# A change to a kernel

A Trainium2 kernel in Tile. Each change is traced through the code before it is run; then its result is given, and at the end why.

## The inputs

From the reference program:

~~~python
kernel_name = 'mk_gnn_preln_d1_gnn_r8_719f78'
~~~

The reference program's inputs, by name, type and shape:

~~~text
x: float32 [12500, 128]
src: int32 [212500]
dst: int32 [212500]
edge_attr_128: float32 [212500, 128]
edge_weight1: float32 [212500, 1]
L0_gnn_Wq: float32 [128, 128]
L0_gnn_bq: float32 [128]
L0_gnn_Wk: float32 [128, 128]
L0_gnn_bk: float32 [128]
L0_gnn_Wv: float32 [128, 128]
L0_gnn_bv: float32 [128]
L0_gnn_Wo: float32 [128, 128]
L0_gnn_bo: float32 [128]
L0_gnn_lam: float32 []
~~~

## The kernel

This version passes the check below. Parts that the changes do not touch are left out, as marked.

~~~python
from contextlib import ExitStack
import concourse.bass as bass
import concourse.tile as tile
from concourse import mybir
from concourse._compat import with_exitstack
F32 = mybir.dt.float32
BF = mybir.dt.bfloat16
I32 = mybir.dt.int32
AF = mybir.ActivationFunctionType
ALU = mybir.AluOpType
AX = mybir.AxisListType
PSUM = bass.MemoryType.PSUM
# ... lines 13 to 20 left out
def general_path(ctx: ExitStack, tc: tile.TileContext, x, src, dst, edge_attr,
                              edge_weight, Wq, bq, Wk, bk, Wv, bv, Wo, bo, lam, out):
    nc = tc.nc
    N, F = x.shape
    E = src.shape[0]
    P = 128
    NH = -(-N // P)
    NREST = N - (NH - 1) * P
    NPART, NFIN = 14, 7
    assert F == P and NH % NPART == 0 and NH % NFIN == 0
    J = E // P
    EREST = E - J * P
    B = 4
    assert J % B == 0 and 0 < EREST < P
    C = 16
# ... lines 36 to 38 left out
    R = 32
    LOG, ATT, DST = 24, 24, 25
    consts = ctx.enter_context(tc.tile_pool(name="consts", bufs=1))
# ... lines 42 to 45 left out
    jp = consts.tile([P, P], I32, name="jp")
    nc.gpsimd.iota(jp, pattern=[[1, P]], base=0, channel_multiplier=-1)
    ident = consts.tile([P, P], F32, name="ident")
    nc.vector.tensor_scalar(ident, jp, 0.0, None, op0=ALU.is_equal)
    ident_b = consts.tile([P, P], BF, name="ident_b")
    nc.vector.tensor_copy(ident_b, ident)
    ident_hi = consts.tile([P, P], BF, name="ident_hi")
    nc.vector.tensor_scalar(ident_hi, ident, float(P), None, op0=ALU.mult)
# ... lines 54 to 67 left out
    end = consts.tile([P, NH], F32, name="end")
# ... lines 69 to 83 left out
    nc.sync.dma_start(bqv[:, 1, :], bv[None, :])
    for b in range(B):
        nc.sync.dma_start(bk_row[:, b, :], bk[None, :])
        nc.sync.dma_start(bo_row[:, b, :], bo[None, :])
    with tc.tile_pool(name="wload", bufs=2) as wload, \
            tc.tile_pool(name="wps", bufs=2, space=PSUM) as wps:
        for w, to in ((Wq, wqv[:, 0, :]), (Wv, wqv[:, 1, :]), (Wk, wk), (Wo, wo)):
            w_in = wload.tile([P, F], F32, name="w_in")
            nc.sync.dma_start(w_in, w)
            w_ps = wps.tile([P, F], F32, name="w_ps")
            nc.tensor.transpose(w_ps, w_in, ident)
# ... lines 95 to 99 left out
    src_i = edges.tile([P, J + 1], I32, name="src_i")
    dst_i = edges.tile([P, J + 1], I32, name="dst_i")
# ... lines 102 to 105 left out
    with tc.tile_pool(name="prep", bufs=1) as prep:
        nc.vector.memset(dst_i[:, J:], 0)
        per_edge(dst, dst_i)
        part = prep.tile([P, J + 1], I32, name="part")
# ... lines 110 to 112 left out
        part = prep.tile([P, J + 1], I32, name="part2")
        nc.vector.tensor_single_scalar(part, dst_i, 7, op=ALU.logical_shift_right)
        nc.vector.tensor_copy(hi_b, part)
        per_edge(src, src_i)
        weight = prep.tile([P, J + 1], F32, name="weight")
        nc.vector.memset(weight[:, J:], 1.0)
        per_edge(edge_weight.rearrange("e o -> (e o)"), weight)
        lam_sb = prep.tile([P, 1], F32, name="lam_sb")
        nc.sync.dma_start(lam_sb, lam[None, :].to_broadcast([P, 1]))
        nc.gpsimd.tensor_tensor(att, weight, lam_sb.to_broadcast([P, J + 1]), op=ALU.pow)
        blank = prep.tile([P, C * R], F32, name="blank")
        nc.vector.memset(blank, 0.0)
        nc.sync.dma_start(ordered[4 * Q - SB:, :].rearrange("(p c) r -> p (c r)", p=P), blank)
# ... lines 126 to 135 left out
    with tc.tile_pool(name="node", bufs=2) as node, \
            tc.tile_pool(name="node_ps", bufs=2, space=PSUM) as node_ps, \
            tc.tile_pool(name="hist", bufs=4) as hist, \
            tc.tile_pool(name="hist_ps", bufs=1, space=PSUM) as hist_ps:
        for lo in range(0, NH, NPART):
# ... lines 141 to 149 left out
            for i in range(NPART):
# ... lines 151 to 154 left out
                nc.tensor.transpose(h_ps, h, ident)
# ... lines 156 to 176 left out
        before = hist.tile([P, 1], F32, name="before", bufs=1)
        nc.vector.tensor_copy(before, before_ps)
        nc.vector.tensor_scalar(end, upto, before, None, op0=ALU.add)
        nc.vector.tensor_sub(start, end, degree)
    def to_rows(pool, at, shape, name):
        p = shape[0]
        a = pool.tile([P] + shape[1:], I32, name=name + "_a")
        b = pool.tile([P] + shape[1:], I32, name=name + "_b")
        c = pool.tile([P] + shape[1:], I32, name=name + "_c")
# ... lines 186 to 192 left out
    with tc.tile_pool(name="work", bufs=3) as work, \
            tc.tile_pool(name="tables", bufs=3) as tables, \
            tc.tile_pool(name="edge_ps", bufs=1, space=PSUM) as edge_ps:
        whole = edge_attr[:J * P, :].rearrange("(p j) f -> p j f", p=P)
        table = start
        for j, nb, p in groups:
# ... lines 199 to 213 left out
            for b in range(nb):
# ... lines 215 to 217 left out
                nc.tensor.matmul(same_ps[:p, b, :p], lo_b[:p, j + b:j + b + 1].to_broadcast([p, p]),
                                 ident_b[:p, :p], start=True, stop=False)
                nc.tensor.matmul(same_ps[:p, b, :p], hi_b[:p, j + b:j + b + 1].to_broadcast([p, p]),
# ... lines 221 to 230 left out
                same = work.tile([P, P], F32, name="same", bufs=2)
# ... lines 232 to 240 left out
            place = work.tile([P, B], I32, name="place")
# ... lines 242 to 244 left out
            for b in range(nb):
                nc.tensor.transpose(eT_ps[:, b, :p], ea[:p, b, :], ident[:p, :p])
# ... lines 247 to 253 left out
            nc.vector.tensor_mul(prod[:p, :nb, 0:2, :], qq[:p, :nb, :, :],
                                 k_ps[:p, :nb, None, :].to_broadcast([p, nb, 2, F]))
# ... lines 256 to 261 left out
            nc.scalar.copy(line[:p, :nb, DST:],
                           dst_f[:p, j:j + nb, None].to_broadcast([p, nb, R - DST]))
# ... lines 264 to 271 left out
    NB = W // P
    lists = ordered.rearrange("(g s e c) r -> s e g (c r)", g=4, s=NS, e=P)
    kept = states.rearrange("(g s e c) r -> s e g c r", g=4, s=NS, e=P)
    with tc.tile_pool(name="scan", bufs=2) as scan, \
            tc.tile_pool(name="scan_ps", bufs=2, space=PSUM) as scan_ps, \
            tc.tile_pool(name="back_ps", bufs=2, space=PSUM) as back_ps:
        last_d, last_m, last_den, last_num = None, None, None, None
        for s in range(NS):
            ls = scan.tile([P, 4, C, R], F32, name="ls", bufs=3)
            nc.sync.dma_start(ls.rearrange("p g c r -> p g (c r)"), lists[s])
            for c0 in range(0, C, NB):
                logit = scan.tile([P, NB, 4 * R], F32, name="logit")
                weight = scan.tile([P, NB, 4 * R], F32, name="weight")
                node_id = scan.tile([P, NB, 4 * R], F32, name="node_id")
                for to, lo, n in ((logit, 0, R), (weight, ATT, 1), (node_id, DST, 1)):
                    nc.gpsimd.tensor_copy(
                        to.rearrange("p c (g r) -> p g c r", g=4),
                        ls[:, :, c0:c0 + NB, lo:lo + n].to_broadcast([P, 4, NB, R]))
# ... lines 290 to 292 left out
                for b in range(NB):
                    cols = slice(b * P, (b + 1) * P)
                    nc.tensor.transpose(l_ps[:, cols], logit[:, b, :], ident)
                    nc.tensor.transpose(a_ps[:, cols], weight[:, b, :], ident)
                    nc.tensor.transpose(d_ps[:, cols], node_id[:, b, :], ident)
# ... lines 298 to 330 left out
                for i, t in enumerate((m[:, 1:], den, num)):
                    t_ps = back_ps.tile([P, NB, 4, R], F32, name="t_ps")
                    for b in range(NB):
                        nc.tensor.transpose(t_ps[:, b].rearrange("p g r -> p (g r)"),
                                            t[:, b * P:(b + 1) * P], ident)
                    nc.scalar.copy(ts[:, :, :, i, :].rearrange("p g b r -> p b g r"), t_ps)
                nc.sync.dma_start(kept[s, :, :, c0:c0 + NB, :].rearrange("e g c r -> e g (c r)"),
                                  ts.rearrange("p g b i r -> p g (b i r)"))
    with tc.tile_pool(name="ends", bufs=1) as ends, \
            tc.tile_pool(name="fin", bufs=2) as fin, \
            tc.tile_pool(name="fin_ps", bufs=2, space=PSUM) as fin_ps:
        valid = ends.tile([P, 4, NH], F32, name="valid")
        pen = ends.tile([P, 4, NH], F32, name="pen")
        spot = ends.tile([P, 4, NH], I32, name="spot")
# ... lines 345 to 356 left out
        for lo in range(0, NH, NFIN):
# ... lines 358 to 365 left out
            for g in range(4):
                m_g = st[:, :, g, 0:LOG]
                nc.vector.tensor_add(m_g, m_g,
                                     pen[:, g, part, None].to_broadcast([P, NFIN, LOG]))
# ... lines 370 to 391 left out
            nc.vector.tensor_mul(score, score,
                                 some[:, part, None].to_broadcast([P, NFIN, HEADS]))
            h = fin.tile([P, NFIN, F], F32, name="h")
            nc.vector.tensor_mul(h.rearrange("p n (h d) -> p (n h) d", d=DIM),
                                 v_sb[:, part, :].rearrange("p n (h d) -> p (n h) d", d=DIM),
                                 score.rearrange("p n h -> p (n h)")[:, :, None]
                                 .to_broadcast([P, NFIN * HEADS, DIM]))
            y = fin.tile([P, NFIN, F], F32, name="y")
            for i in range(0, NFIN, B):
                nb = min(B, NFIN - i)
                h_ps = fin_ps.tile([P, B, P], F32, name="h_ps")
                for b in range(nb):
                    nc.tensor.transpose(h_ps[:, b, :], h[:, i + b, :], ident)
# ... lines 405 to 419 left out
@with_exitstack
def ordered_path(ctx: ExitStack, tc: tile.TileContext, flag, x, src, dst, edge_attr, edge_weight,
                 Wq, bq, Wk, bk, Wv, bv, Wo, bo, lam, out):
    nc = tc.nc
    N, F = x.shape
    E = src.shape[0]
    P = 128
    NI = -(-N // P)
    NP = P * NI
    BE, JN = 512, 4
    NB = -(-E // BE)
    S = 5
    T = (NB + S - 1) // S
    G = T - 1
    RB = 4
    RW = NB // RB
    RC = RB * BE
    EL = E - (NB - 1) * BE
    assert S * G + 1 == NB and NB % RB == 0 and EL % JN == 0
    W = 38
    K3 = 3 * W
    H3 = 3 * HEADS
    R = S * H3
    HEAD = 64
    NU, CU = NI // 2, 7
    CH = 2 * CU
    UN = 2 * P
    LAST = N // 2 - (NU - 1) * P
    assert NI % 2 == 0 and NU % CU == 0 and N % 2 == 0 and 96 <= LAST < P
    START, RATE, NEAR = round(G * BE * N / E), BE * N // E, 90
    PACE, CLOSE = BE * N / E, 60
    def parts_of(u):
        return [s for s in range(S)
                if (s == 0 or START * s - NEAR < UN * (u + 1))
                and (s == S - 1 or UN * u <= START * (s + 1) + NEAR)]
    def stored_at(u):
        of = parts_of(u)
        t = -(-(UN * (u + 1) + NEAR - START * of[0]) // RATE)
        return t + 2 if len(of) == 1 and t < T else None
    dram = ctx.enter_context(tc.tile_pool(name="dram", bufs=1, space=DRAM))
    q_table = dram.tile([NP, F], F32, name="q_table")
    q3_table = dram.tile([3 * NP, F], BF, name="q3_table")
    rel_d = dram.tile([NB, BE], BF, name="rel_d")
    base_d = dram.tile([NB], I32, name="base_d")
    far_d = dram.tile([NB * BE + JN], BF, name="far_d")
    sums = [dram.tile([NP, 2, 2 * H3], F32, name=f"sums{i}") for i in range(S)]
    consts = ctx.enter_context(tc.tile_pool(name="consts", bufs=1))
    jp = consts.tile([P, P], I32, name="jp")
    nc.gpsimd.iota(jp, pattern=[[1, P]], base=0, channel_multiplier=-1)
    ident = consts.tile([P, P], F32, name="ident")
    nc.vector.tensor_scalar(ident, jp, 0.0, None, op0=ALU.is_equal)
    third = consts.tile([P, 1], F32, name="third")
    threes = consts.tile([P, W], F32, name="threes")
    nc.gpsimd.iota(threes, pattern=[[3, W]], base=0, channel_multiplier=-1,
                   allow_small_or_imprecise_dtypes=True)
    blocks = consts.tile([RW, RB], F32, name="blocks")
    nc.gpsimd.iota(blocks, pattern=[[1, RB]], base=0, channel_multiplier=RB,
                   allow_small_or_imprecise_dtypes=True)
    nc.vector.tensor_scalar(threes, threes, 0.0, None, op0=ALU.is_le)
    nc.vector.tensor_reduce(third, threes, AX.X, ALU.add)
    before = consts.tile([P, 1], F32, name="before")
    nc.vector.tensor_scalar(before, third, -1.0, None, op0=ALU.mult)
    ones3 = consts.tile([3, P], BF, name="ones3")
    nc.vector.memset(ones3, 1.0)
    eps = consts.tile([P, 1], F32, name="eps")
    nc.vector.memset(eps, EPS)
    wq, wv, wk, wo = [consts.tile([P, F], F32, name=n) for n in ("wq", "wv", "wk", "wo")]
    b3 = consts.tile([3, 3, F], BF, name="b3")
    bv3, bk3, bo3 = [b3[:, i, None, :].to_broadcast([3, JN, F]) for i in range(3)]
    bq_all = consts.tile([P, F], F32, name="bq_all")
    inv = consts.tile([P, NI], F32, name="inv")
    shift = consts.tile([P, NI], F32, name="shift")
    blank = jp.bitcast(F32)[:, :2 * 2 * H3]
    src_i = consts.tile([P, NB, JN], I32, name="src_i")
    att_t = consts.tile([P, NB, JN], F32, name="att_t")
    K4 = 1 + S * JN
    shows = consts.tile([K4, JN, S, W], BF, name="shows")
    ends_t = [consts.tile([K4, P], BF, name=f"ends_t{i}") for i in range(2)]
    for to in ends_t:
        nc.vector.memset(to[0:1, :], 1.0)
# ... lines 500 to 506 stand in the diff
    edges = ctx.enter_context(ExitStack())
    gath = edges.enter_context(tc.tile_pool(name="gath", bufs=QQ))
    load = edges.enter_context(tc.tile_pool(name="load", bufs=2))
    pinned = {}
    def pin(inst):
        engine = str(inst.ins.engine)
        if engine in pinned:
            tc.add_manual_dep(inst.ins, pinned[engine], mybir.DependencyInfo(
                mybir.DependencyClass.NoSync, mybir.DependencyReason.DATA), reason="in order")
        pinned[engine] = inst.ins.name
        return inst
    def rows_in(to, t, q):
        top, cut = (RW - 1) * RC, 96
        pin(q.dma_start(to[0:cut, :], t[:cut * RC].rearrange("(r c) -> r c", c=RC)))
        pin(q.dma_start(to[cut:RW - 1, :], t[cut * RC:top].rearrange("(r c) -> r c", c=RC)))
        pin(q.dma_start(to[RW - 1:RW, :E - top], t[None, top:E]))
    qqs, st, eas, behind, base_v, places = {}, {}, {}, {}, {}, {}
    def block_rows(t):
        lo = t if t < G else t - 1
        return lo, slice(0, S * G) if t < G else slice(1, S * G + 1)
    def fetch(t):
        if t >= T:
            return
        far = load.tile([R, BE + 1], BF, name="far", bufs=4)
        lo = t * BE
        of = bass.AP(far_d.tensor, far_d.offset + lo, [[G * BE, S], [0, H3], [1, BE + 1]])
        pin(nc.sync.dma_start(far, of))
        _, base_v[t] = nc.values_load_multi_w_load_instructions(
            bases[0:1, t:t + (S - 1) * G + 1:G], engines=[mybir.EngineType.SP], min_val=0, max_val=N - 1,
            skip_runtime_bounds_check_because="the indices of nodes are below N")
        st[t] = dict(far=far)
    def fetch_places(t):
        if t >= G:
            return
        at, part = block_rows(t)
        relb = places[t] = load.tile([P, S, BE], BF, name="relb")
        pin(nc.sync.dma_start(relb, rel_d[part].rearrange("(s b) e -> s b e", b=G)
                              [None, :, at, :].to_broadcast([P, S, BE])))
    def fetch_rows(t, of=range(S)):
        if t >= G:
            return
        if 0 in of:
            st[t]["win"] = load.tile([K3, S, F], BF, name="win")
        for s in of:
            win = pin(nc.sync.dma_start(st[t]["win"][:, s, :],
                                        q3_table[bass.ds(base_v[t][s] * 3, K3), :]))
            apart(win, [term_stores[u] for u in units_of(s, t)])
    def units_of(s, t):
        at = PACE * (s * G + t)
        lo, hi = at - CLOSE, at + CLOSE + W
        return range(max(0, int(lo // UN)), min(NU - 1, int(hi // UN)) + 1)
    term_stores = {}
    def apart(inst, keep=()):
        tc.declare_no_dep(inst.ins, group="terms", keep=keep,
                          reason="rows of other nodes, as checked")
        tc.add_to_no_dep_group("terms", inst.ins)
    def put_terms(u, q3):
        put = pin(nc.sync.dma_start(
            q3_table[3 * u * UN:3 * (u + 1) * UN, :].rearrange("(p k) f -> p (k f)", k=6),
            q3.rearrange("p k t f -> p (k t f)")))
        apart(put)
        term_stores[u] = put.ins
    due_at = {}
    for t in range(G):
        for s in range(S):
            for u in units_of(s, t):
                due_at.setdefault(u, t)
    first_units = [u for u in sorted(due_at, key=lambda u: (due_at[u], u)) if due_at[u] < 5]
    other_units = [u for u in sorted(due_at, key=lambda u: (due_at[u], u)) if due_at[u] >= 5]
    def fetch_edges(t):
        if t < G:
            ea = eas[t] = load.tile([P, S, JN * F], F32, name="ea")
            pin(nc.sync.dma_start(
                ea, edge_attr[:end * BE, :].rearrange("(s b p j) f -> p s b (j f)", s=S, b=G, p=P)
                [:, :, t, :]))
    def gather(g, of=range(JN)):
        if g < end:
            if 0 in of:
                qqs[g] = gath.tile([P, JN, F], F32, name="qq")
            qq = qqs[g]
            s, t = g % S, g // S
            for j in of:
                at = raw_i[:, t, s, j:j + 1] if g < RAW else src_i[:, s * G + t, j:j + 1]
# ... lines 590 to 596 stand in the diff
                if (g - LOOK, j) in behind:
                    tc.add_manual_dep(rows.ins, behind[g - LOOK, j], mybir.DependencyInfo(
                        mybir.DependencyClass.Sync, mybir.DependencyReason.SCHED_ONLY),
                        reason="close behind the products")
    few, sums_of = {}, str(mybir.EngineType.DVE)
    def fetch_few():
        few["i"] = consts.tile([EL, 2], I32, name="few_i")
        for i, t in enumerate((src, dst)):
            pin(nc.sync.dma_start(few["i"][:, i:i + 1], t[end * BE:, None]))
    def gather_few():
        rows = gath.tile([P, JN, F], F32, name="qq")[:EL]
        few["q"], few["ea"] = rows[:, 0:2, :], rows[:, 2, :]
        pin(nc.sync.dma_start(few["ea"], edge_attr[end * BE:, :]))
        for i in range(2):
            pin(nc.gpsimd.indirect_dma_start(
                out=few["q"][:, i, :], out_offset=None, in_=q_table,
                in_offset=bass.IndirectOffsetOnAxis(ap=few["i"][:, i:i + 1], axis=0)))
    def units(t, lo, n, c):
        return t[lo * 2 * P:(lo + n) * 2 * P, :].rearrange("(u p k) c -> p u (k c)", p=P, k=2)
    def nodes_in(to, lo, n, q):
        to = to.rearrange("p (u k) f -> p u (k f)", k=2)
        full = min(lo + n, NU - 1) - lo
        if full < n:
            nc.gpsimd.memset(to[96:, full:, :], 0.0)
            pin(q.dma_start(to[:LAST, full, :],
                            x[(NU - 1) * 2 * P:, :].rearrange("(p k) f -> p (k f)", k=2)))
        pin(q.dma_start(to[:, :full, :], units(x, lo, full, F)))
    with tc.tile_pool(name="prep", bufs=1) as prep, \
            tc.tile_pool(name="node", bufs=2) as node, \
            tc.tile_pool(name="prep_ps", bufs=2, space=PSUM) as prep_ps, \
            tc.tile_pool(name="node_ps", bufs=3, space=PSUM) as node_ps:
        raw_r = prep.tile([S, LEAD * BE], I32, name="raw_r", tag="dst")
        pin(nc.sync.dma_start(raw_r, bass.AP(src.tensor, src.offset, [[G * BE, S], [1, LEAD * BE]])))
        w_in = prep.tile([P, 4, F], F32, name="w_in")
        pin(nc.sync.dma_start(w_in[:, 0, :], Wq))
        xq = prep.tile([P, NI, F], F32, name="xq")
        LOADS = [0, 2, 4] + list(range(CU, NU + 1, CU))
        for lo, hi in zip(LOADS, LOADS[1:]):
            nodes_in(xq[:, 2 * lo:2 * hi, :], lo, hi - lo, nc.sync)
            if lo == 0:
                pin(nc.sync.dma_start(bq_all, bq[None, :].to_broadcast([P, F])))
        def show():
            of = prep.tile([K4, JN, S, W], F32, name="of_f", tag="of", bufs=2)
            nc.gpsimd.iota(of, pattern=[[1, JN], [JN, S], [0, W]], base=1, channel_multiplier=-1,
                           allow_small_or_imprecise_dtypes=True)
            row = prep.tile([1, JN, S, W], F32, name="of_row", tag="of", bufs=2)
            nc.gpsimd.iota(row, pattern=[[0, JN], [0, S], [1, W]], base=1, channel_multiplier=0,
# ... lines 644 to 680 stand in the diff
                nc.gpsimd.tensor_tensor(weight, weight, lam_sb.to_broadcast([RW, RC]), op=ALU.pow)
        def turn_edges(of, to, which=range(RB)):
            cols = of.rearrange("r (a p j) -> r a j p", a=RB, j=JN)
            for a in which:
                t_ps = prep_ps.tile([P, JN, RW], F32, name="t_ps")
                for j in range(JN):
                    pin(nc.tensor.transpose(t_ps[:, j, :], cols[:, a, j, :], ident[:RW, :RW]))
                pin(nc.scalar.copy(to[:, a:NB:RB, :], t_ps.rearrange("p j r -> p r j")))
        src_f = src_r.bitcast(F32)
        def of_tile():
            return prep.tile([P, RC], BF, name="of", bufs=2)[:RW]
        def edges_0():
            pin(nc.vector.tensor_copy(src_f, src_r))
        def edges_1():
            turn_edges(src_f, src_i)
        def edges_2():
            turn_edges(weight, att_t)
        def edges_3():
            for i, lo in enumerate((1, BE, HEAD, 0)):
                pin(nc.vector.tensor_copy(marks[:, i], dst_r[:, lo:lo + (RB - 1) * BE + 1:BE]))
            pin(nc.sync.dma_start(base_d.rearrange("(r a) -> r a", a=RB),
                                  dst_r[:, 1:RC + 1:BE]))
            rel_b = of_tile().rearrange("r (a e) -> r a e", a=RB)
            for a in range(RB):
                pin(nc.vector.tensor_scalar(
                    rel_b[:, a].rearrange("r (j p) -> r p j", j=JN),
                    dst_r[:, 1 + a * BE:1 + (a + 1) * BE].rearrange("r (p j) -> r p j", j=JN),
                    marks[:, 0, a:a + 1], 1.0, op0=ALU.subtract, op1=ALU.add))
            pin(nc.sync.dma_start(rel_d.rearrange("(r a) e -> r a e", a=RB), rel_b))
            pin(nc.sync.dma_start(bases, base_d[None, :]))
        def edges_4():
            cuts = of_tile()
            pin(nc.vector.tensor_tensor(cuts, dst_r[:, 1:], dst_r[:, :RC], op=ALU.is_gt))
            far_b = of_tile()
            pin(nc.scalar.mul(far_b, cuts, -FAR))
            pin(nc.sync.dma_start(far_d[:NB * BE].rearrange("(r c) -> r c", c=RC), far_b))
            pin(nc.sync.dma_start(far_d[None, NB * BE:], far_b[0:1, 0:JN]))
            pin(nc.vector.scalar_tensor_tensor(cuts, dst_r[:, 1:], 0.0, dst_r[:, :RC], op0=ALU.add,
                                               op1=ALU.is_lt, accum_out=worst))
        def turn_w(i, to):
            w_ps = prep_ps.tile([P, F], F32, name="t_ps")
            pin(nc.tensor.transpose(w_ps, w_in[:, i, :], ident))
            pin(nc.scalar.copy(to, w_ps))
        def turn_ws():
            for i, to in ((1, wv), (2, wk), (3, wo)):
                turn_w(i, to)
        def biases():
            terms = prep.tile([1, 3, 3, F], BF, name="terms")
            rest = prep.tile([1, 3, F], F32, name="rest")
            pin(nc.vector.tensor_copy(terms[:, 0], b_row))
            pin(nc.vector.tensor_sub(rest, b_row, terms[:, 0]))
            pin(nc.vector.tensor_copy(terms[:, 1], rest))
            pin(nc.vector.tensor_sub(terms[:, 2], rest, terms[:, 1]))
            for i in range(3):
                pin(nc.sync.dma_start(b3[i:i + 1], terms[:, i]))
        GN = -(-NI // JN)
        NT = NI + RAW * JN
        invs = prep.tile([P, RAW * JN], F32, name="invs")
        shifts = prep.tile([P, RAW * JN], F32, name="shifts")
        def tile_at(i):
            return xq[:, i, :] if i < NI else qqs[(i - NI) // JN][:, (i - NI) % JN, :]
        def columns(of, more, lo, hi):
            return of[:, lo:hi] if lo < NI else more[:, lo - NI:hi - NI]
        def count(i):
            batch = batches[0]
            lo, hi = batch
            if i == lo:
                made["stats"] = node.tile([P, CH, 6], F32, name="stats", bufs=2)
            pin(nc.vector.bn_stats(made["stats"][:, i - lo, :], tile_at(i)))
            if i < hi - 1:
                return
            batches.pop(0)
            n = hi - lo
            stats = made["stats"][:, :n]
            sums3 = node.tile([P, 3, CH], F32, name="sums3", bufs=2)[:, :, :n]
            total, apart, sq = sums3[:, 0], sums3[:, 1], sums3[:, 2]
            pin(nc.vector.tensor_add(total, stats[:, :, 1], stats[:, :, 4]))
            pin(nc.vector.tensor_sub(apart, stats[:, :, 1], stats[:, :, 4]))
            pin(nc.vector.tensor_add(sq, stats[:, :, 2], stats[:, :, 5]))
            pin(nc.vector.scalar_tensor_tensor(apart, apart, F / 4.0, apart, op0=ALU.mult,
                                               op1=ALU.mult))
            pin(nc.vector.tensor_add(sq, sq, apart))
            measured.append((lo, hi, total, sq))
        def ready():
            while measured:
                lo, hi, total, sq = measured.pop(0)
                of = columns(inv, invs, lo, hi)
                pin(nc.scalar.activation(of, sq, AF.Sqrt, bias=eps, scale=1.0 / F))
                pin(nc.vector.reciprocal(of, of))
                pin(nc.vector.scalar_tensor_tensor(columns(shift, shifts, lo, hi), total, -0.5, of,
                                                   op0=ALU.mult, op1=ALU.mult))
        hTs = {}
        def tiles_of(g):
            if g >= GN:
                return range(NI + (g - GN) * JN, NI + (g - GN + 1) * JN)
            return range(g * JN, min(NI, (g + 1) * JN))
        def rectify(g):
            for i in tiles_of(g):
                pin(nc.scalar.activation(tile_at(i), tile_at(i), AF.Relu,
                                         bias=columns(shift, shifts, i, i + 1),
                                         scale=columns(inv, invs, i, i + 1)))
        def turn_h(g):
            n = len(tiles_of(g))
            h_ps = node_ps.tile([P, JN, P], F32, name="h_ps")
            for b, i in enumerate(tiles_of(g)):
                pin(nc.tensor.transpose(h_ps[:, b, :], tile_at(i), ident))
            hT = hTs[g] = node.tile([P, JN, P], F32, name="hT", bufs=2)
            pin(nc.scalar.copy(hT[:, :n], h_ps[:, :n]))
        def nodes_q(g):
            n = len(tiles_of(g))
            q_ps = node_ps.tile([P, JN, F], F32, name="q_ps")
            for b in range(n):
                pin(nc.tensor.matmul(q_ps[:, b, :], hTs[g][:, b, :], wq, start=(b == 0),
                                     stop=(b == n - 1)))
            q = xq[:, g * JN:g * JN + n, :] if g < GN else qqs[g - GN]
            pin(nc.vector.tensor_add(q, q_ps[:, :n], bq_all[:, None, :].to_broadcast([P, n, F])))
            if g < GN:
                pin(nc.sync.dma_start(units(q_table, g * 2, n // 2, F),
                                      q.rearrange("p (u k) f -> p u (k f)", k=2)))
            del hTs[g]
        q3s = {}
        def terms_of(u, half):
            q = xq[:, 2 * u:2 * u + 2, :]
            if half == 0:
                q3 = q3s[u] = node.tile([P, 2, 3, F], BF, name="q3", bufs=3)
                pin(nc.scalar.copy(q3[:, :, 0, :], q))
                pin(nc.vector.tensor_sub(q, q, q3[:, :, 0, :]))
            else:
                q3 = q3s.pop(u)
                pin(nc.scalar.copy(q3[:, :, 1, :], q))
                pin(nc.vector.tensor_sub(q3[:, :, 2, :], q, q3[:, :, 1, :]))
                put_terms(u, q3)
        side = {10: edges_0, 13: edges_1, 16: turn_ws, 17: biases, 19: powers_of_weights}
        turn_w(0, wq)
        made = {}
        bounds = [0, 4, 8] + list(range(20, NI, 12)) + [NI] + list(range(NI + 8, NT, 8)) + [NT]
        batches = list(zip(bounds, bounds[1:]))
        counted, measured = [0], []
        def count_upto(upto):
            while counted[0] < min(upto, NT):
                count(counted[0])
# ... lines 822 to 829 stand in the diff
            if 0 <= g + 1 < GN + RAW:
# ... lines 831 to 838 stand in the diff
                side[g]()
            if g == 16:
                fetch_edges(0)
                fetch_few()
            r = g - GN
            if r == -1:
                for b in range(RAW, LOOK):
                    gather(b)
                gather_few()
                edges_3()
            if r >= 0 and r < len(new):
                terms_of(new[r], 0)
            if 0 < r <= len(new):
                terms_of(new[r - 1], 1)
            if r == 3:
                fetch_places(0)
            if r == 4:
                edges_4()
                fetch(0)
            if r == 6:
                edges_2()
    fin = ctx.enter_context(tc.tile_pool(name="fin", bufs=2))
    def unit_in(to, u):
        to = to.rearrange("p k f -> p (k f)")
        if u < NU - 1:
            pin(nc.sync.dma_start(to, units(x, u, 1, F)[:, 0, :]))
        else:
            pin(nc.vector.memset(to[96:, :], 0.0))
            pin(nc.sync.dma_start(to[:LAST, :],
                                  x[u * UN:, :].rearrange("(p k) f -> p (k f)", k=2)))
    def scores_of(ab, score):
        pin(nc.vector.tensor_add(ab[:, :, 0, :], ab[:, :, 0, :], ab[:, :, 1, :]))
        den, num = ab[:, :, 0, 0:H3], ab[:, :, 0, H3:]
        pin(nc.vector.tensor_scalar(den, den, 1e-30, None, op0=ALU.max))
        pin(nc.vector.reciprocal(den, den))
        pin(nc.vector.tensor_mul(num, num, den))
        pin(nc.vector.tensor_add(score, num[:, :, 0:HEADS], num[:, :, HEADS:2 * HEADS]))
        pin(nc.vector.tensor_add(score, score, num[:, :, 2 * HEADS:]))
    class Nodes:
        def __init__(self, of):
            self.of = of
            self.n = 2 * len(of)
            self.h = self.hT = None
        def load_x(self, to=None):
            self.x = fin.tile([P, JN, F], F32, name="x_in", bufs=5) if to is None else to
            for i, u in enumerate(self.of):
                unit_in(self.x[:, 2 * i:2 * i + 2, :], u)
        def load_sums(self, to=None, more=None):
            self.ab = fin.tile([P, JN, 2, 2 * H3], F32, name="ab", bufs=3) if to is None else to
            for i, u in enumerate(self.of):
                both = slice(2 * i, 2 * i + 2)
                of = parts_of(u)
                def rows(s):
                    return (sums[s][u * UN:(u + 1) * UN].rearrange("(p k) i c -> p k (i c)", p=P))
                pin(nc.sync.dma_start(self.ab[:, both].rearrange("p k i c -> p k (i c)"), rows(of[0])))
                if len(of) > 1:
                    pin(nc.scalar.dma_start(more[:, both].rearrange("p k i c -> p k (i c)"), rows(of[1])))
        def normalize(self, lo, hi):
            if lo == 0 and self.h is None:
                self.h = fin.tile([P, JN, F], F32, name="h", bufs=4)
            for b in range(lo, min(hi, self.n)):
                n = 2 * self.of[b // 2] + b % 2
                pin(nc.scalar.activation(self.h[:, b, :], self.x[:, b, :], AF.Relu,
                                         bias=shift[:, n:n + 1], scale=inv[:, n:n + 1]))
        def scores(self):
            n = self.n
            score = self.score = fin.tile([P, JN, HEADS], F32, name="score")
            scores_of(self.ab[:, :n], score[:, :n])
        def turn(self, to):
            for b in range(self.n):
                pin(nc.tensor.transpose(to[:, b, :], self.h[:, b, :], ident))
            if self.hT is None:
                self.hT = fin.tile([P, JN, P], F32, name="hT")
            pin(nc.scalar.copy(self.hT[:, :self.n], to[:, :self.n]))
        def product(self, to, bias, w):
            pin(nc.tensor.matmul(to[:, :self.n, :], ones3, bias[:, :self.n, :], start=True, stop=False))
            for b in range(self.n):
                pin(nc.tensor.matmul(to[:, b, :], self.hT[:, b, :], w, start=False,
                                     stop=(b == self.n - 1)))
        def project_v(self, to):
            self.held = to
            self.product(to, bv3, wv)
        def weigh(self, to):
            pin(nc.vector.tensor_mul(
# ... lines 923 to 925 left out
                .to_broadcast([P, self.n * HEADS, DIM])))
# ... lines 927 to 937 left out
        def store(self):
            for i, u in enumerate(self.of):
# ... lines 940 to 949 left out
    rest = [u for _, u in todo] + [u for u in range(NU) if stored_at(u) is None]
    rest = [Nodes(rest[i:i + 2]) for i in range(0, len(rest), 2)]
    with tc.tile_pool(name="work", bufs=2) as work, \
            tc.tile_pool(name="scan", bufs=2) as scan, \
            tc.tile_pool(name="ps", bufs=1, space=PSUM) as ps:
# ... lines 955 to 965 left out
        def turn(g):
            eT_ps = ps.tile([P, JN, P], F32, name="eT_ps", bufs=1)
            for j in range(JN):
                pin(nc.tensor.transpose(eT_ps[:, j, :], eas[g // S][:, g % S, j * F:(j + 1) * F], ident))
# ... lines 970 to 988 left out
        def logits(g):
# ... lines 990 to 996 left out
            pin(nc.vector.tensor_mul(prod[:, :, 0:2, :],
                                     qqs[g][:, :, None, :].to_broadcast([P, JN, 2, F]),
# ... lines 999 to 1007 left out
        ends_ab = scan.tile([P, len(rest) * JN, 2, 2 * H3], F32, name="ends_ab", bufs=1)
# ... lines 1009 to 1015 left out
        def turn_logits(t):
            l_ps = small([R, P, JN], "l_ps")
            for j in range(JN):
                pin(nc.tensor.transpose(l_ps[:, :, j], lTs[t][:, j].rearrange("p s c -> p (s c)"),
                                        ident))
# ... lines 1021 to 1025 left out
        def logits_few():
            eT_ps = small([P, EL], "few_ps")
            pin(nc.tensor.transpose(eT_ps, few["ea"], ident[:EL, :EL]))
# ... lines 1029 to 1041 left out
            pin(nc.tensor.transpose(l_ps, l, ident[:EL, :EL]))
# ... lines 1043 to 1090 left out
        def examine():
            n = 5
            seen = scan.tile([RW, n, RB], F32, name="seen", bufs=1)
# ... lines 1094 to 1102 left out
            pin(nc.vector.tensor_scalar(seen[:, 4], worst.to_broadcast([RW, RB]), 0.5, None,
                                        op0=ALU.is_gt))
            some = scan.tile([RW, 1], F32, name="some", bufs=1)
            pin(nc.vector.tensor_reduce(some, seen.rearrange("r i a -> r (i a)"), AX.X, ALU.max))
            some_ps = small([1, RW], "some_ps")
            pin(nc.tensor.transpose(some_ps, some, ident[:RW, :RW]))
# ... lines 1109 to 1123 left out
        def turn_max(t):
# ... lines 1125 to 1127 left out
            for j in range(JN):
                pin(nc.tensor.transpose(m_ps[:n, j, :], d["m"][:, j:width:JN], ident[:R, :R]))
        def powers(t):
            d = st[t]
            back = d["back"] = work.tile([P, JN, S, 2, H3], F32, name="back")
# ... lines 1133 to 1141 left out
        def weigh_powers(t):
# ... lines 1143 to 1146 left out
            pin(nc.vector.tensor_mul(back[:n, :, :, 1, :], back[:n, :, :, 0, :],
                                     att[:n].to_broadcast([n, JN, S, H3])))
# ... lines 1149 to 1163 left out
        def to_rows(t):
# ... lines 1165 to 1167 left out
            for i, (lo, _) in enumerate(trios):
# ... lines 1169 to 1176 left out
        def put_rows(t, of=range(S)):
            for i, (lo, own) in enumerate(trios):
# ... lines 1179 to 1189 left out
        def later(f, t, *more):
            if 0 <= t < T:
                f(t, *more)
# ... lines 1193 to 1221 left out
        assert len(rest) <= len(starts)
# ... lines 1223 to 1225 left out
        def begin_rest(at):
            if at in turned:
                late.update(zip(turned[at], halves(len(turned[at]))))
            for r, (of, begin) in enumerate(zip(rest, starts)):
# ... lines 1230 to 1237 left out
            if at == BEGIN - 1:
                for of in rest:
                    of.more = None
                    if any(len(parts_of(u)) > 1 for u in of.of):
                        more = gath.tile([P, JN, F], F32, name="qq").rearrange("p j f -> p (j f)")
                        of.more = more[:, :of.n * 4 * H3].rearrange(
                            "p (k i c) -> p k i c", k=of.n, i=2)
                        pin(nc.gpsimd.memset(of.more, 0.0))
        banks = []
        def hold(of, apart=False):
# ... lines 1248 to 1267 left out
        for g in range(end):
            s, t = g % S, g // S
            nodes_before(t, s)
            gather(g + LOOK)
# ... lines 1272 to 1321 left out
            if g < S:
                of = [u for u in range(NU) if g in parts_of(u)]
                pin(nc.scalar.dma_start(
                    sums[g][of[0] * UN:(of[0] + len(of)) * UN].rearrange(
                        "(n p) i c -> p n (i c)", p=P),
                    blank[:, None, :].to_broadcast([P, 2 * len(of), 2 * 2 * H3])))
# ... lines 1328 to 1334 left out
        hold(rest[0], True)
# ... lines 1336 to 1352 left out
        for r, of in enumerate(rest):
            of.load_sums(ends_ab[:, r * JN:r * JN + of.n], of.more)
        hold(rest[1])
        more_banks()
        for r in (2, 3):
            hold(rest[r])
        banks.append(last_pair.held)
        hold(rest[4])
# ... lines 1361 to 1364 left out
        ab = ends_ab[:, :sum(of.n for of in rest)]
        for r, of in enumerate(rest):
            if of.more is not None:
                some = ends_ab[:, r * JN:r * JN + of.n]
                pin(nc.vector.tensor_add(some, some, of.more))
        score = scan.tile([P, len(rest) * JN, HEADS], F32, name="end_score", bufs=1)
        scores_of(ab, score[:, :ab.shape[1]])
        for r, of in enumerate(rest):
            of.score = score[:, r * JN:(r + 1) * JN]
        for r in range(len(rest) + 2):
            if r < len(rest):
                rest[r].weigh(rest[r].held)
            if 0 <= r - 1 < len(rest):
                rest[r - 1].turn(small([P, JN, P], "node_ps"))
            if 0 <= r - 2:
                rest[r - 2].project_o(small([P, JN, F], "node_ps"))
                rest[r - 2].add_x(nc.vector)
                rest[r - 2].store()
@with_exitstack
def kernel_body(ctx: ExitStack, tc: tile.TileContext, x, src, dst, edge_attr,
                              edge_weight, Wq, bq, Wk, bk, Wv, bv, Wo, bo, lam, out):
    nc = tc.nc
    given = (x, src, dst, edge_attr, edge_weight, Wq, bq, Wk, bk, Wv, bv, Wo, bo, lam, out)
    flags = ctx.enter_context(tc.tile_pool(name="flags", bufs=1))
    flag = flags.tile([1, 1], I32, name="flag")
    ordered_path(tc, flag, *given)
    other = nc.values_load(flag[0:1, 0:1], min_val=0, max_val=1)
    with tc.If(other != 0):
        general_path(tc, *given)
_INS = ['x', 'src', 'dst', 'edge_attr_128', 'edge_weight1', 'L0_gnn_Wq', 'L0_gnn_bq', 'L0_gnn_Wk',
        'L0_gnn_bk', 'L0_gnn_Wv', 'L0_gnn_bv', 'L0_gnn_Wo', 'L0_gnn_bo', 'L0_gnn_lam']
_OUTS = [((12500, 128), 'float32')]
def kernel(**inputs):
# ... lines 1398 to 1408 left out
    for i, (shape, dtype) in enumerate(_OUTS):
# ... lines 1410 to 1416 left out
~~~

## The check

Each version is built for the chip and then run in the instruction-level simulator with its race detector on. The run must end, and the outputs must be finite and agree with the reference within bounds. A version can fail by a data race, a semaphore race, a deadlock, NaN or inf, wrong values, a read of memory that it has not written, or a refusal by the build. The simulator fills memory that was never written with NaN and refuses most reads of bytes that still belong to an earlier tile. Tile gives a tile its slot at its first write; tiles of one tag take their slots in the order in which the code first writes them, while other ready work may be reordered; a deadlock over slots is found when the kernel is built.

## Change 1, to the kernel above

~~~diff
--- before.py
+++ after.py
@@ -500,7 +500,7 @@
     bases = consts.tile([1, NB], I32, name="bases")
     marks = consts.tile([RW, 4, RB], F32, name="marks")
     worst = consts.tile([RW, 1], F32, name="worst")
-    LEAD, RAW = 2, 6
+    LEAD, RAW, AHEAD = 2, 10, 11
     raw_i = consts.tile([P, LEAD, S, JN], I32, name="raw_i")
     LOOK, QQ, BEGIN = 20, 22, 12
     end = S * G
@@ -590,7 +590,7 @@
                 rows = pin(nc.gpsimd.indirect_dma_start(
                     out=qq[:, j, :], out_offset=None, in_=x if g < RAW else q_table,
                     in_offset=bass.IndirectOffsetOnAxis(ap=at, axis=0)))
-                if g < RAW:
+                if g < RAW and g * JN + j >= AHEAD:
                     tc.add_manual_dep(rows.ins, pinned[sums_of], mybir.DependencyInfo(
                         mybir.DependencyClass.Sync, mybir.DependencyReason.SCHED_ONLY),
                         reason="one for each group of nodes")
@@ -644,37 +644,38 @@
                            allow_small_or_imprecise_dtypes=True)
             nc.vector.tensor_scalar(shows, of, 0.0, -1.0, op0=ALU.is_equal, op1=ALU.mult)
             nc.vector.tensor_copy(shows[0:1], row)
-        show()
-        def raw_indices():
-            of = prep.tile([S, LEAD, P, JN], F32, name="raw_f", tag="weight")
-            for t in range(LEAD):
-                pin(nc.vector.tensor_copy(
-                    of[:, t], raw_r.rearrange("s (t p j) -> s t p j", t=LEAD, j=JN)[:, t]))
-                t_ps = prep_ps.tile([P, JN, S], F32, name="t_ps")
-                for j in range(JN):
-                    pin(nc.tensor.transpose(t_ps[:, j, :], of[:, t, :, j], ident[:S, :S]))
-                pin(nc.vector.tensor_copy(raw_i[:, t], t_ps.rearrange("p j s -> p s j")))
-        raw_indices()
+        raw_f = prep.tile([S, LEAD, P, JN], I32, name="raw_f", tag="weight")
+        def raw_indices(t):
+            pin(nc.vector.tensor_copy(
+                raw_f[:, t], raw_r.rearrange("s (t p j) -> s t p j", t=LEAD, j=JN)[:, t]))
+            t_ps = prep_ps.tile([P, JN, S], F32, name="t_ps")
+            for j in range(JN):
+                pin(nc.tensor.transpose(t_ps[:, j, :], raw_f[:, t, :, j], ident[:S, :S]))
+            pin(nc.vector.tensor_copy(raw_i[:, t], t_ps.rearrange("p j s -> p s j")))
+        raw_indices(0)
+        for i in range(AHEAD):
+            gather(i // JN, [i % JN])
         src_r = prep.tile([RW, RC], I32, name="src_r")
         weight = prep.tile([RW, RC], F32, name="weight", tag="weight")
         dst_r = prep.tile([RW, RC + 1], I32, name="dst_r", tag="dst")
         rest = E - (RW - 1) * RC
-        pin(nc.vector.memset(src_r[96:, rest:], 0))
-        pin(nc.vector.memset(weight[96:, rest:], 1.0))
-        pin(nc.vector.memset(dst_r[96:, 1 + rest:], N))
-        pin(nc.vector.memset(dst_r[:, 0:1], -1))
-        nc.vector.memset(blank, 0.0)
-        rows_in(src_r, src, nc.sync)
-        for i, w in enumerate((Wv, Wk, Wo)):
-            pin(nc.sync.dma_start(w_in[:, i + 1, :], w))
-        rows_in(dst_r[:, 1:], dst, nc.sync)
-        pin(nc.sync.dma_start(dst_r[1:, 0:1], dst[RC - 1:(RW - 1) * RC:RC, None]))
-        rows_in(weight, edge_weight.rearrange("e o -> (e o)"), nc.sync)
         lam_sb = prep.tile([RW, 1], F32, name="lam_sb")
-        pin(nc.sync.dma_start(lam_sb, lam[None, :].to_broadcast([RW, 1])))
         b_row = prep.tile([1, 3, F], F32, name="b_row")
-        for i, b in enumerate((bv, bk, bo)):
-            pin(nc.sync.dma_start(b_row[:, i, :], b[None, :]))
+        def load_edges():
+            pin(nc.vector.memset(src_r[96:, rest:], 0))
+            pin(nc.vector.memset(weight[96:, rest:], 1.0))
+            pin(nc.vector.memset(dst_r[96:, 1 + rest:], N))
+            pin(nc.vector.memset(dst_r[:, 0:1], -1))
+            nc.vector.memset(blank, 0.0)
+            rows_in(src_r, src, nc.sync)
+            for i, w in enumerate((Wv, Wk, Wo)):
+                pin(nc.sync.dma_start(w_in[:, i + 1, :], w))
+            rows_in(dst_r[:, 1:], dst, nc.sync)
+            pin(nc.sync.dma_start(dst_r[1:, 0:1], dst[RC - 1:(RW - 1) * RC:RC, None]))
+            rows_in(weight, edge_weight.rearrange("e o -> (e o)"), nc.sync)
+            pin(nc.sync.dma_start(lam_sb, lam[None, :].to_broadcast([RW, 1])))
+            for i, b in enumerate((bv, bk, bo)):
+                pin(nc.sync.dma_start(b_row[:, i, :], b[None, :]))
         def powers_of_weights():
             lam_v = nc.values_load(lam_sb[0:1, 0:1].bitcast(I32))
             with tc.If(lam_v != 0x3F800000):
@@ -822,8 +823,10 @@
                 counted[0] += 1
         count_upto(8)
         ready()
+        raw_indices(1)
+        show()
+        load_edges()
         new = list(first_units)
-        assert RAW * JN < GN
         for g in range(-2, GN + max(RAW, len(new) + 1)):
             if g + 2 < GN + RAW:
                 rectify(g + 2)
@@ -831,8 +834,10 @@
                 turn_h(g + 1)
             if 0 <= g < GN + RAW:
                 nodes_q(g)
-            if 0 <= g < RAW * JN:
-                gather(g // JN, [g % JN])
+            if 0 <= g < GN:
+                more = RAW * JN - AHEAD
+                for i in range(AHEAD + g * more // GN, AHEAD + (g + 1) * more // GN):
+                    gather(i // JN, [i % JN])
             ready()
             count_upto(4 * (g + 8))
             if g in side:
~~~

### Trace

1. Hunks in order.
 (a) `LEAD, RAW, AHEAD = 2, 10, 11`: RAW goes from 6 to 10. It sizes `invs`, `shifts` and NT, and counts the `qq` tiles taken from `x`.
 (b) In `gather`, the manual dependency on `pinned[sums_of]` now applies only from flat row index 11.
 (c) `show()` moves later. `raw_f` becomes one I32 tile `[S, LEAD, P, JN]`, tag "weight". `raw_indices(t)` is split per t. Eleven gathers are issued early. The memsets and loads move into `load_edges()`.
 (d) `raw_indices(1)`, `show()` and `load_edges()` are called after `ready()`, and the assert is dropped.
 (e) The other raw gathers spread over g = 0..GN-1.

2. Sizes. N = 12500, so NI = 98, and GN = ceil(98/4) = 25. NT = 98 + 40 = 138. `bounds` is 0, 4, 8, 20, 32, ..., 92, 98, 106, 114, 122, 130, 138. No batch exceeds 12 columns, against `CH` = 14, so `stats` and `sums3` fit. `invs` and `shifts` grow from 24 to 40 floats per partition, a total of 128 bytes more.

3. Is `raw_i` large enough for ten raw tiles? `s, t = g % S, g // S` with S = 5: g = 0..9 gives t = 0 or 1, and `raw_i` has LEAD = 2. The early loop `for i in range(AHEAD)` covers flat rows 0..10, which is g = 0, 1, 2, all with t = 0. `raw_indices(0)` stands directly before it, and every column `raw_i[:, 0]` is written there. Closed for the index's order.

4. Do the later raw gathers cover exactly rows 11..39? `more` = 29. At g = 0 the range is 11 to 11 + 29//25 = 12, so row 11. At g = 12 it is 11 + 348//25 = 24 to 11 + 377//25 = 26, so rows 24 and 25. At g = 24 it is 11 + 696//25 = 38 to 40, so rows 38 and 39. No row is left out. The first t = 1 row is 20, long after `raw_indices(1)`.

5. Is a `qq` tile counted or rectified before its gather is issued? `count_upto(4 * (g + 8))` first passes 98 at g = 17, which asks up to index 99, raw rows 0 and 1. By then 11 + 18*29//25 = 31 rows are issued. At g = 23 it asks for 124, raw rows up to 25, with 38 issued. At g = 24 it asks for 128, rows up to 29, with all 40 issued. `rectify(g + 2)` first meets a raw tile at g = 23, namely raw rows 0..3. The order holds throughout.

6. Slots of `qq`: QQ = 22. Raw tiles 0..9, then `for b in range(RAW, LOOK)` makes 10..19, and `gather_few` makes one more: 21 tiles. They fit. The `q_table` gathers start at r = -1, which is g = 24, after `nodes_q(24)` in the same trip. The table's last store is therefore traced first.

7. Tags "weight" and "dst" have one slot each. `weight` gets its slot at its first write, `memset(weight[96:, ...])` in `load_edges()`, and `raw_f` is last read in `raw_indices(1)` before it. `dst_r` is first written there too, after `raw_r`'s last read. Having the `tile()` calls earlier does no harm, since the slot is given at the first write. `blank` overlays `jp`, whose read for `ident` comes before. `rest` inside `load_edges` is the integer `E - (RW - 1) * RC` at the call, because the list named `rest` is made later.

8. Waits removed in (b): the dependency was SCHED_ONLY, with the reason "one for each group of nodes". The data edges from `raw_i` to the gather and from the gather to `bn_stats` stay tracked by tile accesses. No hazard is opened.

9. Now the operand types in (c). Before: `of = prep.tile([S, LEAD, P, JN], F32, ...)`, so the `tensor_copy` from I32 `raw_r` converted indices to float, the transpose moved floats, and the copy into `raw_i` turned them back into integers. After: `raw_f` is I32. The copy from `raw_r` makes no conversion, and `nc.tensor.transpose(t_ps[:, j, :], raw_f[:, t, :, j], ident[:S, :S])` hands TensorE an I32 data operand, an F32 identity and an F32 destination `t_ps = prep_ps.tile([P, JN, S], F32, ...)`. Is any conversion left? No bitcast stands in the call, and nothing else writes `raw_f`. Compare `src_f = src_r.bitcast(F32)`, where `edges_0` converts numerically in place and the transpose sees F32.

10. Is it legal? The Trainium skill's PSUM page says TensorE writes fp32, except that transposes write the input dtype uncast. An I32 input therefore does not match an F32 output tile, and the TensorE notes describe bf16, fp8 and fp32 matmul operands, with no integer matmul. A builder check of operand type, or of output against input type, meets this call at the first `raw_indices(0)`, while the kernel is traced. The exact wording of that check is not printed.

11. If the build let it through, what follows? Bits moved uncast leave small integers below 12500 in F32 words, which read as subnormals. `tensor_copy(raw_i[:, t], ...)` then converts F32 to I32 and gives 0 for all. Every raw gather would fetch row 0 of `x`, and the first ten tiles' q rows would be wrong: finite but wrong. Only an engine that converted I32 numerically on load would save the values, and no printed line gives that.

12. Weighing. The schedule, slot and index changes of steps 3 to 8 all close. The transpose of an I32 tile against an F32 identity into F32 PSUM is certain on every schedule and is met while the kernel is being built, ahead of any run. The forecast is a refusal by the build over the operand type, with wrong values as the second possibility.

Verdict before the run: the build refuses it (chance of passing: 5 in 100).

### Result

The version was refused by the build.

~~~text
AssertionError: matmul: lhsT has dtype dt.int32 and rhs dt.float32; when either input is float32 or float32r both must have the same dtype (the compiler back end fails NEFF generation with NCC_IBIR034 "Mixing of 32-bit and non-32-bit Matmult inputs not supported"); tensor_copy one operand into a tile of the other's dtype
  line 1418, in kernel: kernel_body(tc, *args)
  line 1395, in kernel_body: ordered_path(tc, flag, *given)
  line 655, in ordered_path: raw_indices(0)
  line 653, in raw_indices: pin(nc.tensor.transpose(t_ps[:, j, :], raw_f[:, t, :, j], ident[:S, :S]))
~~~

## Trying a fix

Steps 9 and 10 found this fault: the message's lhsT of dt.int32 is `raw_f`, and its rhs of dt.float32 is `ident[:S, :S]`, met at `raw_indices(0)`. The repair tried here supplies float indices, so `raw_f` becomes F32 again and its `tensor_copy` converts.

~~~diff
--- before.py
+++ after.py
@@ -645,5 +645,5 @@
             nc.vector.tensor_scalar(shows, of, 0.0, -1.0, op0=ALU.is_equal, op1=ALU.mult)
             nc.vector.tensor_copy(shows[0:1], row)
-        raw_f = prep.tile([S, LEAD, P, JN], I32, name="raw_f", tag="weight")
+        raw_f = prep.tile([S, LEAD, P, JN], F32, name="raw_f", tag="weight")
         def raw_indices(t):
             pin(nc.vector.tensor_copy(
~~~

With F32 in `raw_f` both transpose operands and `t_ps` share one dtype, and the two copies convert indices below 12500 exactly, as before the change. The tile keeps its byte size. What remains is what the refusal hid: the order of slots for tags "weight" and "dst", the `t_ps` slots, the 21 `qq` tiles and the shifted gathers. Steps 3 to 8 found those closed, except the `t_ps` slots, which they did not examine, so a pass is likely, with a slot deadlock or a space total as the leftover risk. Chance of passing: 85 in 100.

The patched version passed the check.

The run confirms that F32 in `raw_f` satisfies the build and that the early gathers and moved loads pass with it; no run tested those hunks alone, and the patched version was not run on a chip. The patch cures the fault for the check, since the first copy again converts the indices. It adds no order and gives up only the I32 type of `raw_f`.

## Why change 1 failed

A PE transpose is a matmul with the data as one operand and the identity as the other, as the Trainium skill's page "TensorE: Matmul & The Clock Gate" says, so the build's rule for matmul inputs applies: when one input is float32, the other must be too. Before the change the transpose read the F32 tile `of`; its copy from `raw_r` did the conversion, and the copy into `raw_i` turned the values back.

On a chip. The build refuses this version, so no program exists and nothing reaches a chip.

The trace in hindsight. Step 9 decided it, and step 10 placed the refusal at the first `raw_indices(0)`, as reported. The message names the mismatch of the two inputs; the output against input type, which step 10 also offered, is not what it names.

One clause of step 10 is too wide: the TensorE notes do name perf modes for UINT8, so "no integer matmul" does not follow from them. The refusal does not need that clause: the message rests on the unequal dtypes of the two inputs, which step 9 had listed.

Recounted and holding in steps 4 to 6: row 11 at g = 0, rows 24 and 25 at g = 12, rows 38 and 39 at g = 24; 31 rows issued by the end of the gathers of g = 17; 21 `qq` tiles against 22 slots. `nodes_q(24)` issues the last `q_table` store before the `gather(b)` calls of the same trip.

Step 11's zeros were not run. The pass of the patched version agrees with the slot, index and dropped-dependency findings of steps 3 to 8 in the simulator.

To carry over. Where either input of a matmul or PE transpose is float32 or float32r, check that both have the same dtype. When a staging tile in front of one changes dtype, check also which copy now does the integer-to-float conversion.
